# A change to a kernel

A Trainium2 kernel in raw Bass. Each change is traced through the code before it is run; then its result is given, and at the end why.

## The inputs

From the reference program:

~~~python
kernel_name = 'mk_seq_postln_d1_jaxref_r4_309a5f'
~~~

The reference program's inputs, by name, type and shape:

~~~text
L0_attn_x: float32 [8, 512, 256]
L0_attn_in_proj_w: float32 [512, 256]
L0_attn_in_proj_b: float32 [512]
L0_attn_conv_w: float32 [256, 1, 4]
L0_attn_conv_b: float32 [256]
L0_attn_bc_w: float32 [32, 256]
L0_attn_bc_b: float32 [32]
L0_attn_dt_w: float32 [256, 256]
L0_attn_dt_b: float32 [256]
L0_attn_A_log: float32 [256, 16]
L0_attn_D: float32 [256]
L0_attn_out_w: float32 [256, 256]
L0_attn_out_b: float32 [256]
L0_attn_ln_g: float32 [256]
L0_attn_ln_b: float32 [256]
L0_ffn_router_weight: float32 [8, 256]
L0_ffn_router_bias: float32 [8]
L0_ffn_gate_up_proj: float32 [8, 1024, 256]
L0_ffn_gate_up_proj_bias: float32 [8, 1024]
L0_ffn_down_proj: float32 [8, 256, 512]
L0_ffn_down_proj_bias: float32 [8, 256]
~~~

## The kernel

This version passes the check below. Parts that the changes do not touch are left out, as marked.

~~~python
from contextlib import ExitStack
import numpy as np
import concourse.bass as bass
from concourse import mybir
F32 = mybir.dt.float32
F32R = mybir.dt.float32r
BF16 = mybir.dt.bfloat16
U32 = mybir.dt.uint32
I32 = mybir.dt.int32
ALU = mybir.AluOpType
ACT = mybir.ActivationFunctionType
AX = mybir.AxisListType
P = 128
SEQS, LEN, D = 8, 512, 256
TOKENS = SEQS * LEN
STATE, TAPS = 16, 4
HALVES = D // P
CHPG = P // STATE
GROUPS = D // CHPG
SLOTS = STATE
TT = LEN // P
EPS = 1e-5
E, TOPK, INNER = 8, 4, 512
# ... lines 24 to 30 left out
CH = INNER // P
# ... lines 32 to 40 left out
    def at(self, d):
        return Seq(self.half, self.off + d)
class Round:
    FIRST, LAST = -1, SEQS + 1
    def __init__(self, seq, like):
        self.s, self.like = seq, like
# ... lines 47 to 52 left out
        self.last = like == Round.LAST
    def blocks(self):
        d, a, c = self.d, self.a, self.c
        scanning, over = d and self.b, d and not self.b
        return (["tr0", "tr1", "rt"] * d + ["in0", "in1"] * a + ["cnt"] * scanning + ["o0", "o1"] * c + ["cnt"] * over
                + ["cv0", "cv1", "dt0", "dt1", "bc", "in2", "in3"] * a)
    def block(self, name):
        start = sum(len(Round(Seq(0, i), i).blocks()) for i in range(Round.FIRST, self.like))
        k = start + self.blocks().index(name)
        return k % 2, k // 2 + 1
ROUNDS = [Round(Seq(0, i), i) for i in range(Round.FIRST, Round.LAST + 1)]
def constants():
# ... lines 65 to 69 left out
    c["ident"] = p[:, None] == col[None, :]
# ... lines 71 to 75 left out
    c["slot"] = np.broadcast_to(np.arange(TOPK)[:, None], (P, TOPK, E))
# ... lines 77 to 82 left out
assert EARLY_SEQS * LEN * TOPK - E * (TILE - 1) > (EARLY - 1) * TILE
TILES = TOKENS * TOPK // TILE + E
# ... lines 85 to 106 left out
FIRST_SMALL = (("ident", P), ("rate", GROUPS), ("b_bc", 2), ("b_or_c", 2), ("b_in", 4), ("b_conv", HALVES),
               ("b_dt", HALVES), ("skip", HALVES), ("taps", HALVES, TAPS))
SMALL = FIRST_SMALL + (("wr", KD, E), ("lower", E, E), ("upper", E, E), ("slot", TOPK, E), ("queue", E),
# ... lines 110 to 113 left out
def build(nc, ctx, ins, out):
# ... lines 115 to 123 left out
    def ps(name, cols, at=ctx):
# ... lines 125 to 127 left out
    bc_rows = nc.dram_tensor("bc_rows", [2, STATE, 2, LEN], F32).ap()
# ... lines 129 to 133 left out
    small = sb("small", sum(int(np.prod(shape)) for _, *shape in SMALL))
    at, small_parts = 0, {}
    for name, *shape in SMALL:
        small_parts[name] = part(small, at, *shape)
        at += int(np.prod(shape))
    (ident, raw_rate, b_bc, b_or_c, b_in, b_conv, b_dt, skip, tap, wr, lower, upper, slot, c_queue, c_spill, token,
     ln_g, ln_b, b_router) = small_parts.values()
    FIRST_COLS = sum(int(np.prod(shape)) for _, *shape in FIRST_SMALL)
# ... lines 142 to 153 left out
    expo = sb("expo", HALVES, LEN)
    rest = sb("rest", HALVES, LEN)
# ... lines 156 to 162 left out
    spot = sb("spot", TT, TOPK, E)
    spot_sum = sb("spot_sum", TT, TOPK)
    index = [sb(f"index{i}", TT * TOPK, dt=U32) for i in range(2)]
    last_index = sb("last_index", TT * TOPK, dt=U32)
# ... lines 167 to 174 left out
    taps = sb("taps", HALVES * TAPS, P, at=one)
# ... lines 176 to 182 left out
    A = KD * LEN
    xt = part(first_raw, 0, KD, LEN)
    xpad = part(first_raw, 2 * A, HALVES, TAPS - 1 + LEN)
    relu = part(first_raw, A, HALVES, LEN)
    xc = [sb(f"xc{i}", HALVES, LEN, at=one) for i in range(2)]
    sg = [sb(f"sg{i}", HALVES, LEN, at=one) for i in range(2)]
    RING, AHEAD = 4, 6
    SKEW = 14
    bc = [part(tile, SKEW, 2, 2, LEN).bitcast(F32) for tile in (first_wh, first_wl)]
    bc += [part(sb(f"bc{i}", 4 * LEN + 16, at=one), SKEW, 2, 2, LEN) for i in range(2, RING)]
    bc_out = sb("bc_out", LEN, at=one)
# ... lines 194 to 196 left out
    dt = [sb(f"dt{i}", HALVES, LEN, at=one) for i in range(2)]
    decay = [sb(f"decay{i}", 2, LEN, at=one) for i in range(AHEAD)]
    state = [sb(f"state{i}", 2, LEN, at=one) for i in range(4)]
    read = sb("read", 4, 2, LEN, at=one)
    w = sb("w", KD, NW, at=one)
    before = sb("before", P, dt=BF16, at=one)
# ... lines 203 to 206 left out
    y = part(y_or_rows, 0, HALVES, LEN)
# ... lines 208 to 218 left out
    x1t = sb("x1t", KD, LEN, at=one)
# ... lines 220 to 226 left out
    p_u = ps("p_u", HALVES * LEN, at=pone)
    p_bu = ps("p_bu", 2 * LEN, at=pone)
    p_y = [ps(f"p_y{i}", LEN, at=pone) for i in range(2)]
# ... lines 230 to 234 left out
    s_silu, s_exp, s_log, s_sg, s_rest, s_sum, s_dt, s_u = (
        sem(n) for n in ("s_silu", "s_exp", "s_log", "s_sg", "s_rest", "s_sum", "s_dt", "s_u"))
    s_put = [sem(f"s_put{i}") for i in range(2)]
    s_rep = [sem(f"s_rep{i}") for i in range(RING)]
    s_order, s_decay, s_bu, s_state, s_read, s_added = (
        sem(n) for n in ("s_order", "s_decay", "s_bu", "s_state", "s_read", "s_added"))
# ... lines 241 to 243 left out
    s_offset, s_t, s_less = sem("s_offset"), sem("s_t"), sem("s_less")
# ... lines 245 to 257 left out
    first_loads.append((small[:, 0:FIRST_COLS], ins["small"][:, 0:FIRST_COLS]))
    loads = [(w[:, k, DT_:NW], ins["weights"][k, :, DT_:NW]) for k in range(KD)]
    loads += [(reorder[:, :], ins["pick"]), (small[:, FIRST_COLS:], ins["small"][:, FIRST_COLS:]),
# ... lines 261 to 265 left out
    PAIRS = SLOTS // 2
    def arrived(eng, s, t):
        pair = t // 2
        eng.wait_ge(s_rep[pair % RING], 16 * (PAIRS // RING * s.n + pair // RING + 1))
    def row_of(t, which):
        return bc[t // 2 % RING][:, t % 2, which, :]
    def of_state(t, which):
        return row_of(t, which).unsqueeze(1).broadcast_to([P, HALVES, LEN])
    def halves_done(s, t):
        return HALVES * (SLOTS * s.n + t + 1)
    def flat(ap):
        return ap.rearrange("p a b -> p (a b)")
    def full(eng, r, name):
        bank, n = r.block(name)
        eng.wait_ge(bank_full[bank], n)
        return p_bank[bank], bank_read[bank]
    c_tile, past = part(flat(expo[:, :, :]), 0, PLANNED, E), part(flat(expo[:, :, :]), PLANNED * E, 2, PLANNED, E)
    t_expert, t_start, t_row, t_valid = (rest[:, 0, PLANNED * i:PLANNED * (i + 1)] for i in range(4))
    one_row, used, full_e, early_upto, early_first, tiles_e, done, upto, first, start_e = (
        rest[:, 1, E * i:E * (i + 1)] for i in range(10))
    pairs_f = rest[:, 1, 10 * E:10 * E + 1]
# ... lines 287 to 291 left out
    raw_w.append(sb("raw_w1", W_ALL, at=two))
    wh.append(sb("wh1", NWE, dt=F32R, at=two))
    wl.append(sb("wl1", NWE, dt=F32R, at=two))
    bias = [sb(f"bias{i}", 2, CH, at=two) for i in range(2)]
# ... lines 296 to 328 left out
    s_wh, s_wl, s_bias = sem("s_wh"), sem("s_wl"), sem("s_bias")
# ... lines 330 to 334 left out
    def list_tiles(dve, steps, lo, hi, upto, first, start):
# ... lines 336 to 342 left out
        dve.tensor_reduce(expert, up, AX.X, ALU.add)
# ... lines 344 to 347 left out
        yield from steps.step(dve.tensor_reduce(begin, down, AX.X, ALU.add))
        dve.tensor_scalar(expert, expert, float(QUEUE), float(-E * QUEUE), ALU.mult, ALU.add)
        yield from steps.step(dve.tensor_tensor(row, tile[:, :, 0], begin, ALU.subtract))
        yield from steps.step(dve.tensor_scalar(row, row, float(TILE), None, ALU.mult))
        yield from steps.step(dve.tensor_tensor(row, row, expert, ALU.add))
        yield from steps.step(dve.tensor_tensor(row, row, valid, ALU.mult))
        yield from steps.step(dve.tensor_scalar(row, row, float(E * QUEUE), None, ALU.add))
        yield from steps.step(dve.tensor_copy(row_i[:, lo:hi], row))
        dve.memset(scrap[:, 0:1], 0.0).then_inc(s_tables, 1)
    def plan_early(dve, steps):
# ... lines 358 to 363 left out
        yield from steps.step(dve.tensor_tensor_scan(early_upto[:, :], one_row[:, :], full_e[:, :], 0.0, ALU.mult, ALU.add))
# ... lines 365 to 367 left out
    def plan_rest(dve, steps):
        dve.tensor_scalar(done[:, :], early_first[:, :], -1.0, float(EARLY), ALU.mult, ALU.add)
        yield from steps.step(dve.tensor_tensor(used[:, :], base[:, :], c_queue[:, :], ALU.subtract))
        dve.tensor_scalar(done[:, :], done[:, :], 0.0, None, ALU.max)
        yield from steps.step(dve.tensor_scalar(used_i[:, :], used[:, :], float(TILE - 1), None, ALU.add))
# ... lines 373 to 376 left out
        yield from steps.step(dve.tensor_tensor_scan(upto[:, :], one_row[:, :], tiles_e[:, :], float(EARLY), ALU.mult, ALU.add))
        yield from steps.step(dve.tensor_tensor(first[:, :], upto[:, :], tiles_e[:, :], ALU.subtract))
        dve.tensor_scalar(pairs_f[:, :], upto[:, E - 1:E], -1.0, None, ALU.add)
# ... lines 380 to 389 left out
        at = slice(part * GU // 2, (part + 1) * GU // 2) if part < 2 else slice(GU, NWE)
        act.activation(wh[t.p][:, at], raw_w[t.p][:, at], ACT.Copy).then_inc(s_wh, 1)
    def rest_of_weights(dve, t, part):
        dve.wait_ge(s_wh, 3 * t.n + 1 + part)
        if part == 0:
            after(dve, s_gu, CH * (t.n - 1))
        if part == 2:
            after(dve, s_down, CH * (t.n - 1))
        at = slice(part * GU // 2, (part + 1) * GU // 2) if part < 2 else slice(GU, NWE)
        last = dve.tensor_tensor(wl[t.p][:, at], raw_w[t.p][:, at], wh[t.p][:, at].bitcast(F32), ALU.subtract)
        if part > 0:
            last.then_inc(s_wl, 1)
    def transpose_tile(pe, t):
        pe.wait_ge(s_rows[t.p], 16 * (t.use + 1))
        after(pe, s_xl, KD * t.n)
        for k in range(KD):
            for a in range(SUBS):
                mm = pe.transpose(p_x[k][:, a * P:(a + 1) * P], xq[t.p][:, a, k * P:(k + 1) * P], ident[:, :])
            mm.then_inc(s_tr, 1)
    AHEAD_OF_LOOP = CH
    def up_projection(pe, t, i):
        n = CH * t.n + i
        if i == 0:
            pe.wait_ge(s_xl, KD * (t.n + 1))
            pe.wait_ge(s_wl, 2 * t.n + 1)
        after(pe, s_up, n - 1)
        for to, at in ((p_g[i % 2], i * P), (p_up[i % 2], INNER + i * P)):
# ... lines 417 to 422 left out
    def read_gate(act, t, i):
# ... lines 424 to 428 left out
        act.activation(gate_v[i % 2][:, :], p_g[i % 2][:, :], ACT.Silu, bias=bias[t.p][:, 0, i:i + 1], scale=ALPHA)
    def read_up(act, t, i):
        act.activation(up_v[i % 2][:, :], p_up[i % 2][:, :], ACT.Identity, bias=bias[t.p][:, 1, i:i + 1])\
# ... lines 432 to 468 left out
    def read_bias(dve, t):
        dve.wait_ge(s_w[t.p], 16 * (t.use + 1))
        dve.tensor_scalar(bias[t.p][:, 0, :], raw_w[t.p][:, NWE:NWE + CH], ALPHA, None, ALU.mult)
        dve.tensor_scalar(bias[t.p][:, 1, :], raw_w[t.p][:, NWE + CH:NWE + 2 * CH], 1.0, None, ALU.add)
        dve.tensor_copy(b_down[t.p][:, :], raw_w[t.p][:, NWE + 2 * CH:W_ALL]).then_inc(s_bias, 1)
    def load_weights(sp, t):
        expert = sp.value_load(expert_i[0:1, bass.ds(t.n, 1)], min_val=0, max_val=E - 1)
        after(sp, s_wl, 2 * (t.n - 1))
# ... lines 477 to 493 left out
    def pe_stage1(pe):
        pe.wait_ge(s_set_dve, 1)
        for _ in range(WARM):
            pe.matmul(p_y[0][:, :], flat(squares[:, 0:1, 0:P]), flat(squares[:, 0:2, :]), start=True, stop=True)
        pe.wait_ge(s_first, FIRST_SETUP)
        def order_rate():
            pe.wait_ge(s_const, SETUP)
            for h in range(HALVES):
                mm = pe.transpose(p_y[h][0:STATE, 0:P], raw_rate[:, STATE * h:STATE * (h + 1)], ident[:, :])
# ... lines 503 to 512 left out
        def block(r, name):
            bank, n = r.block(name)
            after(pe, bank_read[bank], n - 1)
            return p_bank[bank], bank_full[bank]
# ... lines 517 to 522 left out
        def project(r, m):
            bank, done = block(r, f"in{m}")
# ... lines 525 to 527 left out
        def convolve(r, h, some):
            if r.like == Round.FIRST:
                pe.wait_ge(s_set_dve, 2)
            if 0 in some:
                bank, _ = block(r, f"cv{h}")
                src, n = r.block(f"in{h}")
                pe.wait_ge(bank_read[src], n)
            b, _ = r.block(f"cv{h}")
            for j in some:
                mm = pe.matmul(p_bank[b][:, :], taps[:, TAPS * h + j, :], xpad[:, h, j:j + LEN],
                               start=(j == 0), stop=(j == TAPS - 1))
            if TAPS - 1 in some:
                mm.then_inc(bank_full[b], 1)
        def from_xc(r, name, at, n):
            bank, done = block(r, name)
# ... lines 543 to 545 left out
        def sum_states(s, t):
            n = SLOTS * s.n + t
# ... lines 548 to 551 left out
            pe.wait_ge(s_read, n + 1)
            for h in range(HALVES):
                mm = pe.matmul(p_y[h][:, :], ident[:, :], read[:, t % 4, h, :], start=False, stop=(t == SLOTS - 1))
            mm.then_inc(s_added, 1)
        def project_out(r, b):
            bank, done = block(r, f"o{b}")
# ... lines 558 to 560 left out
            for i in range(2):
# ... lines 562 to 567 left out
                mm = pe.matmul(to, ident[:, :], x[:, 2 * b + i, :], start=False, stop=True)
            mm.then_inc(done, 1)
        def transpose_rows(r, k):
            bank, done = block(r, f"tr{k}")
            s = r.s.at(-2)
            pe.wait_ge(s_x1, s.n + 1)
            for t in range(TT):
                mm = pe.transpose(bank[:, t * P:(t + 1) * P], rows_of_seq(s)[:, t, k * P:(k + 1) * P], ident[:, :])
            mm.then_inc(done, 1)
        def route(r):
            bank, done = block(r, "rt")
            for k in range(KD):
                src, n = r.block(f"tr{k}")
                pe.wait_ge(bank_read[src], n)
            for t in range(TT):
                for k in range(KD):
                    mm = pe.matmul(bank[:, t * E:(t + 1) * E], x1t[:, k, t * P:(t + 1) * P], wr[:, k, :],
                                   start=(k == 0), stop=(k == KD - 1))
            mm.then_inc(done, 1)
        def count(r):
            bank, done = block(r, "cnt")
            pe.wait_ge(s_chosen, r.s.at(-2).n + 1)
            pe.matmul(bank[:, 0:(TT + 1) * E], before[:, :], flat(chosen[:, :, :]), start=True, stop=False,
                      skip_group_check=True)
            for t in range(TT):
                n = TT - t
                mm = pe.matmul(bank[:, (t + 1) * E:(TT + 1) * E], ones[:, :],
# ... lines 595 to 602 stand in the diff
                if r.like == SEQS and t == 1:
                    pe.wait_ge(s_bu, halves_done(r.s, -1))
                    transpose_tile(pe, Seq(0, 0))
                if t < 2 and r.c:
                    sum_states(r.s.at(-1), SLOTS - 2 + t)
                if r.d and t == 0 and r.like < SEQS:
                    transpose_rows(r, 0)
                    transpose_rows(r, 1)
                if r.d and t == 1:
                    route(r)
                if r.last and t == 1:
                    transpose_tile(pe, Seq(0, 1))
                if r.a and t == 2:
                    project(r, 0)
                    project(r, 1)
                if r.d and r.b and t == 2:
                    count(r)
                if r.c and t == 3:
                    project_out(r, 0)
                    project_out(r, 1)
                if r.like == SEQS and t == 4:
                    for i in range(AHEAD_OF_LOOP):
                        if i == 2:
                            count(r)
                        up_projection(pe, Seq(0, 0), i)
                        if i == 2:
# ... lines 629 to 634 stand in the diff
                if r.a and t in (5, 6):
                    half = TAPS // 2 * (t - 5)
                    convolve(r, 1, range(half, half + TAPS // 2))
                if r.like == Round.FIRST and t == 5:
                    order_rate()
                if r.a and t == 8:
                    for i in range(HALVES):
                        from_xc(r, f"dt{i}", DT_ + i * P, P)
                    from_xc(r, "bc", BC, 2 * STATE)
                if r.like == Round.FIRST and t == 9:
                    place_rate()
                if r.a and t in (10, 11):
                    project(r, t - 8)
                if t >= 2 and r.b:
                    if t == 2 and r.like == 0:
                        pe.wait_ge(s_set_dve, SET_DVE)
                    sum_states(r.s, t - 2)
    def act_stage1(act):
        first, second = Seq(0, 0), Seq(0, 1)
        def load_table(func):
            act.activation(table[:, :], table[:, :], func, scale=0.0).then_inc(s_table, 1)
        act.wait_ge(s_set_dve, 1)
# ... lines 657 to 663 left out
        def rate_exp():
            act.wait_ge(s_order, 2)
            act.activation(flat(rate[:, :, :]), p_u[:, 0:GROUPS], ACT.Exp).then_inc(s_set_act, 1)
        def store_in(r, m):
            s = r.s.at(1)
            bank, done = full(act, r, f"in{m}")
            if m == 2:
                after(act, s_y, s.n - 1)
            to = xpad[:, m, TAPS - 1:TAPS - 1 + LEN] if m < 2 else sg[s.p][:, m - 2, :]
            act.activation(to, bank[:, :], ACT.Identity, bias=b_in[:, m:m + 1]).then_inc(done, 1)
        def store_conv(r, h):
            s = r.s.at(1)
            bank, done = full(act, r, f"cv{h}")
            after(act, s_added, SLOTS * (s.n - 2) + 1)
            func = ACT.Silu if r.like == Round.FIRST else ACT.Identity
            act.activation(xc[s.p][:, h, :], bank[:, :], func, bias=b_conv[:, h:h + 1]).then_inc(done, 1)
        def silu(r):
            s = r.s.at(1)
            for name in ("cv0", "cv1"):
                bank, n = r.block(name)
                act.wait_ge(bank_read[bank], n)
            if r.like == Round.FIRST:
                act.activation(table[:, :], table[:, :], ACT.Copy).then_inc(s_silu, 1)
            else:
                act.activation(flat(xc[s.p][:, :, :]), flat(xc[s.p][:, :, :]), ACT.Silu).then_inc(s_silu, 1)
        def silu_gate(r):
            s = r.s.at(1)
            for name in ("in2", "in3"):
                bank, n = r.block(name)
                act.wait_ge(bank_read[bank], n)
            act.activation(flat(sg[s.p][:, :, :]), flat(sg[s.p][:, :, :]), ACT.Silu).then_inc(s_sg, 1)
        def store_dt(r, h):
            bank, done = full(act, r, f"dt{h}")
            if h == 0 and r.b:
                act.wait_ge(s_dt, r.s.n + 1)
            act.activation(relu[:, h, :], bank[:, :], ACT.Relu, bias=b_dt[:, h:h + 1])
            act.activation(expo[:, h, :], bank[:, :], ACT.Abs, bias=b_dt[:, h:h + 1]).then_inc(done, 1)
# ... lines 701 to 717 stand in the diff
            bank, done = full(act, r, "bc")
            if r.b:
                act.wait_ge(s_put[r.s.p], 16 * (r.s.use + 1))
            if r.like == Round.FIRST:
                act.wait_ge(s_set_dve, 3)
            act.activation(bc_out[0:2 * STATE, :], bank[0:2 * STATE, :], ACT.Identity, bias=b_bc2[0:2 * STATE, 0:1])\
               .then_inc(done, 1)
        def decays(s, t):
            after(act, s_state, halves_done(s, t - AHEAD))
            if t == 0:
                act.wait_ge(s_dt, s.n + 1)
            for h in range(HALVES):
                act.activation(decay[(SLOTS * s.n + t) % AHEAD][:, h, 1:LEN], dt[s.p][:, h, 1:LEN], ACT.Exp, scale=rate[:, h, t:t + 1])\
                   .then_inc(s_decay, 1)
        def load_x(r):
            s = r.s
            after(act, s_residual, s.n)
            act.dma_start(x[:, :, :], ins["x"][bass.ds(s.n, 1), :, :].rearrange("s (t p) d -> (s p) t d", p=P))\
               .then_inc(s_x, 16)
        def start_total(r):
            s = r.s.at(-1)
# ... lines 739 to 747 left out
        def variance(r, which):
            s = r.s.at(-1)
            if which == 0:
                for b in range(2):
                    bank, n = r.block(f"o{b}")
# ... lines 753 to 755 left out
            act.activation(neg_16th[:, which, :], row_sum[:, which, :], ACT.Copy, scale=-1.0 / (16 * D))
            act.activation(neg_mean[:, which, :], row_sum[:, which, :], ACT.Copy, scale=-1.0 / D).then_inc(s_mean, 1)
            act.wait_ge(s_mean, 2 * s.n + which + 1)
            for t in range(TT):
                last = act.activation(squares[:, t, :], z[:, t, :], ACT.Square, bias=neg_16th[:, which, t:t + 1],
                                      scale=1.0 / 16, accum_out=var[:, which, t:t + 1])
            last.then_inc(s_var, 1)
        def apply_norm(s, which, to, done):
            act.wait_ge(s_rstd, 2 * s.n + which + 1)
            for t in range(TT):
                last = act.activation(to[:, t, 0:D], z[:, t, :], ACT.Identity, bias=neg_mean[:, which, t:t + 1],
                                      scale=rstd[:, which, t:t + 1])
# ... lines 768 to 777 left out
        def router_exp(r):
            s = r.s.at(-2)
            act.wait_ge(s_rexp, 2 * s.n + 1)
            act.activation(flat(ex[:, :, :]), flat(ex[:, :, :]), ACT.Exp).then_inc(s_rexp, 1)
        DECAYS = {0: (2,), 1: (3,), 2: (4, 5), 3: (6,), 4: (7, 8), 5: (9, 10), 6: (11,), 9: (12,), 10: (13,),
                  12: (14,), 13: (15,)}
        for r in ROUNDS:
            for t in range(SLOTS):
# ... lines 786 to 792 left out
                    copy_product(act, first, 1)
                    for i in (2, 3):
                        read_gate(act, first, i)
                        read_up(act, first, i)
                    for k in range(KD):
                        copy_tile(act, second, k)
                    copy_product(act, first, 2)
                if r.d and t == 3:
                    router_exp(r)
                if r.a and t == 7:
                    store_conv(r, 1)
                    silu(r)
                    if r.b:
                        silu_gate(ROUNDS[ROUNDS.index(r) - 1])
                        load_table(ACT.Exp)
                    if r.like == Round.FIRST:
                        act.wait_ge(s_silu, 1)
                        load_table(ACT.Exp)
                if r.b and not r.a and t == 7:
                    silu_gate(ROUNDS[ROUNDS.index(r) - 1])
                if r.a and t == 9:
                    softplus_exp(r)
# ... lines 815 to 826 stand in the diff
                if r.next_b and r.b and t >= SLOTS - 2:
                    decays(r.s.at(1), t - SLOTS + 2)
                if r.a and r.b and t == 10:
                    softplus_log(r)
                if r.like == SEQS and t == 0:
                    act.wait_ge(s_read, SLOTS * (SEQS - 1) + 4 * RING - 4)
                    for i in range(3):
                        copy_weights(act, first, i)
                if r.last and t == 0:
                    copy_weights(act, second, 1)
                if r.d and t == 0:
                    store_x1t(r, 0)
                    store_x1t(r, 1)
                if r.a and t == 2:
                    store_in(r, 0)
                    store_in(r, 1)
                if r.c and r.b and t == 4:
                    take_out(r, 0)
                    take_out(r, 1)
                if r.a and t == 5:
                    store_conv(r, 0)
                if r.c and r.b and t == 5:
# ... lines 849 to 856 left out
                if r.like == Round.FIRST and t == 7:
# ... lines 858 to 870 left out
    def dve_setup(dve):
# ... lines 872 to 874 left out
        for i in range(HALVES * TAPS):
            dve.tensor_scalar(taps[:, i, :], ident[:, :], tap[:, i // TAPS, i % TAPS:i % TAPS + 1], None, ALU.mult)
        for h in range(2):
            last = dve.memset(xpad[:, h, 0:TAPS - 1], 0.0)
# ... lines 879 to 881 left out
        dve.tensor_reduce(b_bc2[:, :], b_bc[:, :], AX.X, ALU.add).then_inc(s_set_dve, 1)
# ... lines 883 to 885 left out
        for i in range(3):
# ... lines 887 to 889 left out
            steps.then(dve.scalar_tensor_tensor(b_parts[:, :], b_part[:, :], ident[:, i:i + 1], b_parts[:, :],
                                                ALU.mult, ALU.add))
    def dve_setup_rest(dve):
        dve.memset(neg_half[:, :], -0.5)
        for i, value in enumerate((-1.0 / (16 * D), -1.0 / D, EPS)):
            dve.memset(norm_c[:, i, :], value)
        dve.tensor_copy(base[:, :], c_queue[:, :])
        dve.tensor_scalar(lower[:, :, :], lower[:, :, :], -SMALLEST, None, ALU.mult)
        dve.tensor_copy(before[:, :], c_before)
        dve.tensor_copy(ones[:, :], ones_f)
        dve.memset(scrap[:, 2:3], 0.0).then_inc(s_left, 1)
        dve.memset(chosen[:, :, :], 0.0)
        for h in range(HALVES):
            dve.tensor_scalar(skip_w[:, h, :], ident[:, :], skip[:, h:h + 1], None, ALU.mult)
        dve.memset(y_or_rows[:, HALVES * LEN:], 0.0)
        for h in range(2):
            last = dve.memset(rows[h][:, :, :], 0.0)
        last.then_inc(s_set_dve, 1)
        for i in range(AHEAD):
            last = dve.memset(decay[i][:, :, 0:1], 0.0)
        last.then_inc(s_set_dve, 1)
    def negate_rate(dve):
        dve.wait_ge(s_set_act, 2)
        dve.tensor_scalar(rate[:, :, :], rate[:, :, :], -1.0, None, ALU.mult).then_inc(s_set_dve, 1)
    def dve_stage1(dve):
# ... lines 915 to 920 stand in the diff
        def add_log(r):
            s = r.s.at(1)
            dve.wait_ge(s_log, s.n + 1)
            dve.tensor_tensor(flat(relu[:, :, :]), flat(relu[:, :, :]), flat(logp[:, :, :]), ALU.add).then_inc(s_sum, 1)
        def scan_inputs(r):
            s = r.s.at(1)
            dve.wait_ge(s_sum, s.n + 1)
            dve.wait_ge(s_rest, s.n + 1)
            dve.tensor_tensor(flat(dt[s.p][:, :, :]), flat(relu[:, :, :]), flat(rest[:, :, :]),
                              ALU.subtract if r.like == Round.FIRST else ALU.add).then_inc(s_dt, 1)
        def drive(r):
            s = r.s.at(1)
            dve.wait_ge(s_dt, s.n + 1)
            dve.wait_ge(s_silu, s.n + 1)
            after(dve, s_bu, halves_done(s, -1))
            dve.tensor_tensor(p_u[:, :], flat(dt[s.p][:, :, :]), flat(xc[s.p][:, :, :]), ALU.mult).then_inc(s_u, 1)
        def weigh_inputs(s, t, h):
            if t == 0 and h == 0:
                dve.wait_ge(s_u, s.n + 1)
            if h == 0:
                arrived(dve, s, t)
            after(dve, s_state, halves_done(s, t - 2) + h + 1)
            dve.tensor_tensor(p_bu[:, h * LEN:(h + 1) * LEN], p_u[:, h * LEN:(h + 1) * LEN], row_of(t, 0), ALU.mult)\
               .then_inc(s_bu, 1)
        def scan(s, t, h):
            dve.wait_ge(s_bu, halves_done(s, t - 1) + h + 1)
            dve.wait_ge(s_decay, halves_done(s, t - 1) + h + 1)
            if h == 0:
                after(dve, s_read, SLOTS * s.n + t - 3)
            dve.tensor_tensor_scan(state[t % 4][:, h, :], decay[(SLOTS * s.n + t) % AHEAD][:, h, :], p_bu[:, h * LEN:(h + 1) * LEN],
                                   0.0, ALU.mult, ALU.add).then_inc(s_state, 1)
        def gate(r):
            s = r.s.at(-1)
            dve.wait_ge(s_added, SLOTS * (s.n + 1))
# ... lines 955 to 958 left out
        def residual(r):
            s = r.s.at(-1)
            dve.wait_ge(s_scaled, s.n + 1)
            for t in range(TT):
                last = dve.scalar_tensor_tensor(z[:, t, :], z[:, t, :], 1.0, x[:, t, :], ALU.mult, ALU.add,
                                                accum_out=row_sum[:, 1, t:t + 1])
            last.then_inc(s_residual, 1)
        def last_moments(k, which, some, source):
# ... lines 967 to 975 left out
            dve.tensor_scalar(last_mv[:, which, cols, 1], last_mv[:, which, cols, 1], EPS, None, ALU.add)
# ... lines 977 to 979 left out
        def last_norm1(r):
            half = TT // 2
            for b in range(2):
# ... lines 983 to 985 left out
                for t in some:
                    last = dve.scalar_tensor_tensor(z[:, t, :], bank[:, t % 2 * D:(t % 2 + 1) * D], last_neg[:, 0, t:t + 1],
                                                    ln_g[:, :], ALU.add, ALU.mult)
                last.then_inc(done, 1)
            for b in range(2):
                bank, n = r.block(f"o{b}")
                dve.wait_ge(bank_read[bank], n)
                dve.wait_ge(s_last_rstd, b + 1)
                for t in range(half * b, half * (b + 1)):
                    last = dve.scalar_tensor_tensor(z[:, t, :], z[:, t, :], rstd[:, 0, t:t + 1], x[:, t, :], ALU.mult, ALU.add)
            last.then_inc(s_last_z, 1)
        def last_norm2(r):
# ... lines 998 to 1002 left out
            for t in range(TT):
                last = dve.tensor_scalar(rows_of_seq(s)[:, t, 0:D], z[:, t, :], last_neg[:, 1, t:t + 1], rstd[:, 1, t:t + 1],
                                         ALU.add, ALU.mult)
            last.then_inc(s_x1, 1)
        def rank_experts(r, steps):
            s = r.s.at(-2)
            bank, done = full(dve, r, "rt")
            dve.tensor_tensor(lg[:, :, :], bank[:, 0:TT * E].rearrange("p (t e) -> p t e", e=E),
                              b_router[:, :].unsqueeze(1).broadcast_to([P, TT, E]), ALU.add).then_inc(done, 1)
            b, n = r.block("rt")
# ... lines 1013 to 1019 left out
            yield from steps.step(dve.tensor_reduce(rank[:, :, :], cmp[:, :, :, :], AX.X, ALU.add))
            dve.tensor_scalar(chosen[:, 0:TT, :], rank[:, :, :], float(TOPK), None, ALU.is_lt).then_inc(s_chosen, 1)
            dve.tensor_tensor(ex[:, :, :], lg[:, :, :], top[:, :].unsqueeze(2).broadcast_to([P, TT, E]), ALU.subtract)\
               .then_inc(s_rexp, 1)
        def weigh_experts(r, steps):
# ... lines 1025 to 1028 left out
            yield from steps.step(dve.tensor_reduce(den[:, 0, :], ex[:, :, :], AX.X, ALU.add))
            yield from steps.step(dve.reciprocal(den[:, 1, :], den[:, 0, :]))
            dve.tensor_tensor(rows_of_seq(s)[:, :, COL_WEIGHT:COL_WEIGHT + E], ex[:, :, :],
                              den[:, 1, :].unsqueeze(2).broadcast_to([P, TT, E]), ALU.mult)
        def take_counts(r, steps):
            bank, done = full(dve, r, "cnt")
            steps.then(dve.tensor_tensor(place[:, :, :], bank[:, 0:TT * E].rearrange("p (t e) -> p t e", e=E),
                                         base[:, :].unsqueeze(1).broadcast_to([P, TT, E]), ALU.add))
            dve.tensor_tensor(base[:, :], base[:, :], bank[:, TT * E:(TT + 1) * E], ALU.add).then_inc(done, 1)
        def places(r, steps):
            s = r.s.at(-2)
            yield from steps.step(dve.tensor_tensor(spot[:, :, :, :], rank[:, :, :].unsqueeze(2).broadcast_to([P, TT, TOPK, E]),
                                         slot[:, :, :].unsqueeze(1).broadcast_to([P, TT, TOPK, E]), ALU.is_equal))
            yield from steps.step(dve.tensor_tensor(spot[:, :, :, :], spot[:, :, :, :],
                                         place[:, :, :].unsqueeze(2).broadcast_to([P, TT, TOPK, E]), ALU.mult))
            yield from steps.step(dve.tensor_reduce(spot_sum[:, :, :], spot[:, :, :, :], AX.X, ALU.add))
        plan_steps = Steps(dve, s_plan, 0, 0)
        plan = plan_early(dve, plan_steps)
        early, second = Seq(0, 0), Seq(0, 1)
        for r in ROUNDS:
            for t in range(SLOTS):
                if r.like == Round.FIRST and t == 2:
                    dve_setup_rest(dve)
                    make_padding(dve)
                if r.b:
# ... lines 1054 to 1064 stand in the diff
                if r.like == SEQS and t == 3:
                    for k in range(KD):
                        rest_of_tile(dve, early, k)
                    read_bias(dve, early)
                    copy_tokens(dve, early)
                    last_norm1(r)
                    last_norm2(r)
                if r.like == SEQS and t == 10:
                    for i in (0, 1):
                        clip_up(dve, early, i)
                        product_of_chunk(dve, early, i)
                if r.last and t == 2:
                    rest_of_product(dve, early, 0)
                if r.d and t == 3:
                    take_counts(r, route_steps)
                if r.last and t == 3:
                    b, n = r.block("cnt")
                    dve.wait_ge(bank_read[b], n)
                    dve.tensor_copy(base_i[:, :], base[:, :]).then_inc(s_ends, 1)
                    rest_of_product(dve, early, 1)
                    rest_of_weights(dve, second, 0)
                    rest_of_weights(dve, second, 1)
                    for k in range(KD):
                        rest_of_tile(dve, second, k)
                    for i in (2, 3):
                        clip_up(dve, early, i)
                        product_of_chunk(dve, early, i)
                    rest_of_product(dve, early, 2)
                if r.d and t == 6:
                    weave(weigh_experts(r, route_steps), places(r, route_steps))
                    assert route_steps.k == ROUTE_STEPS
                    dve.tensor_copy(index_of(r.s.at(-2))[:, :], flat(spot_sum[:, :, :])).then_inc(s_index, 1)
                if r.like == Round.FIRST and t == 10:
# ... lines 1098 to 1103 left out
                if r.like == Round.FIRST and t == 13:
# ... lines 1105 to 1107 left out
                if r.a and t == SLOTS - 1:
# ... lines 1109 to 1113 left out
    def pool_stage1(pool):
        pool.wait_ge(s_set_dve, SET_DVE)
        def read_state(s, t):
            n = SLOTS * s.n + t
            pool.wait_ge(s_state, halves_done(s, t))
            after(pool, s_added, n - 3)
            pool.tensor_tensor(read[:, t % 4, :, :], state[t % 4][:, :, :], of_state(t, 1), ALU.mult).then_inc(s_read, 1)
        def softplus_rest(r):
            s = r.s.at(1)
            pool.wait_ge(s_less, s.n)
            pool.tensor_tensor(rest[:, :, :], rest[:, :, :], expo[:, :, :], ALU.add).then_inc(s_rest, 1)
        def power(s, which):
            pool.wait_ge(s_var, 2 * s.n + which + 1)
            pool.tensor_tensor(rstd[:, which, :], var[:, which, :], norm_c[:, 2, :], ALU.add).then_inc(s_eps, 1)
# ... lines 1128 to 1131 left out
                .then_inc(s_rstd, 1)
        def last_power(k, which, some):
            pool.wait_ge(s_last_eps, k + 1)
            pool.tensor_tensor(rstd[:, which, some], last_mv[:, which, some, 1], neg_half[:, some], ALU.pow)\
                .then_inc(s_last_rstd, 1)
        def scale(r):
            s = r.s.at(-1)
            pool.wait_ge(s_normed1, s.n + 1)
            pool.tensor_tensor(z[:, :, :], z[:, :, :], ln_g[:, :].unsqueeze(1).broadcast_to([P, TT, D]), ALU.mult)\
                .then_inc(s_scaled, 1)
        def add_offset(r):
            s = r.s.at(-1)
            pool.wait_ge(s_x, 16 * (s.n + 1))
            pool.tensor_tensor(x[:, :, :], x[:, :, :], ln_b[:, :].unsqueeze(1).broadcast_to([P, TT, D]), ALU.add)\
                .then_inc(s_offset, 1)
        def scatter(s, some):
            if 0 in some:
                pool.wait_ge(s_index, s.n + 1)
                after(pool, s_scrap, s.n)
                pool.tensor_tensor(scrap[:, 1:2], neg_half[:, 0:1], neg_half[:, 0:1], ALU.mult).then_inc(s_scrap, 1)
            for i in some:
                pool.indirect_dma_start(queues, bass.IndirectOffsetOnAxis(ap=index_of(s)[:, i:i + 1], axis=0),
# ... lines 1154 to 1159 stand in the diff
            pool.wait_ge(s_bu, halves_done(r.s, t))
            if r.d and t == 2:
                pool.wait_ge(s_rexp, 2 * r.s.at(-2).n + 1)
            if r.like == SEQS - 1 and t == 2:
                pool.wait_ge(s_tables, 1)
            if r.d and t == 6:
                pool.wait_ge(s_index, r.s.at(-2).n + 1)
            if r.c and t == 8:
                pool.wait_ge(s_residual, r.s.at(-1).n + 1)
            if r.a and t == 12:
                pool.wait_ge(s_dt, r.s.at(1).n + 1)
            if r.a and t == 15:
                pool.wait_ge(s_u, r.s.at(1).n + 1)
        def release_rows(r):
            s = r.s.at(-3)
            pool.wait_ge(s_scat[s.p], 16 * TT * TOPK * (s.use + 1))
            pool.wait_ge(s_total[s.p], 16 * (s.use + 1))
            pool.wait_ge(s_left, s.n + 1)
# ... lines 1178 to 1185 stand in the diff
                    scatter(r.s.at(-3), LATE_SCATTERS[t])
                if r.c and r.b and t == 12:
                    power(r.s.at(-1), 1)
                if r.b:
                    while_scanning(r, t)
                if t == 0 and r.c:
                    read_state(r.s.at(-1), SLOTS - 1)
                if t > 0 and r.b:
                    read_state(r.s, t - 1)
                if r.a and r.b and t == 10:
                    softplus_rest(r)
                if r.d and r.a and t == SLOTS - 1:
# ... lines 1198 to 1213 stand in the diff
                    scale(r)
            if r.last:
                scatter(r.s.at(-2), range(TT * TOPK // 2))
        def scatter_rest():
            scatter(ROUNDS[-1].s.at(-2), range(TT * TOPK // 2, TT * TOPK))
        return scatter_rest
    def sp_stage1(sp):
        def load_sequence(r):
            s = r.s.at(1)
            if r.like > Round.FIRST:
                bank, n = Round(r.s.at(-1), r.like - 1).block("in3")
                sp.wait_ge(bank_full[bank], n)
            sp.dma_start(xt[:, :, :], ins["x_t"][bass.ds(s.n, 1), :, :].rearrange("s (k p) l -> (s p) k l", p=P))\
              .then_inc(s_xt, 16)
        def put(r):
            s = r.s.at(1)
            after(sp, s_read, SLOTS * (s.n - 1))
            bank, n = r.block("bc")
            sp.wait_ge(bank_read[bank], n)
            sp.dma_start(bc_rows[s.p, :, :, :].rearrange("n i l -> i n l"), bc_out[0:2 * STATE, :]).then_inc(s_put[s.p], 16)
        def replicate(s, pair):
            if pair == 0:
                sp.wait_ge(s_put[s.p], 16 * (s.use + 1))
            after(sp, s_read, SLOTS * s.n + 2 * (pair - RING + 1))
            rows_of = bc_rows[s.p, 2 * pair:2 * pair + 2, :, :]
            sp.dma_start(bc[pair % RING][:, :, :, :], rows_of.unsqueeze(0).broadcast_to([P, 2, 2, LEN]))\
              .then_inc(s_rep[pair % RING], 16)
        for i in range(Round.FIRST, SEQS):
            r = Round(Seq(0, i), i)
            if r.like == Round.FIRST:
# ... lines 1244 to 1248 left out
            for pair in range(PAIRS):
                if i == SEQS - 1 and pair == RING:
# ... lines 1251 to 1258 left out
    def last_pair(eng):
        return eng.value_load(pairs_i[0:1, 0:1], min_val=TOKENS * TOPK // TILE // 2 - 1, max_val=TILES // 2 - 1)
# ... lines 1261 to 1271 left out
    def pe_stage2(pe):
        ends = []
        def down_projection(t, i):
            n = CH * t.n + i
            if i == 0:
                if not has_earlier(t):
                    for name in ("rt", "cnt"):
                        bank, k = Round(Seq(0, Round.LAST), Round.LAST).block(name)
                        pe.wait_ge(bank_read[bank], k)
                pe.wait_ge(s_wl, 2 * t.n + 2)
# ... lines 1282 to 1305 left out
    def act_stage2(act):
        ends = []
        def weigh_output(t):
            act.wait_ge(s_share, t.n + 1)
            for a in range(SUBS):
                if a % 2 == 0:
                    act.wait_ge(s_o, 2 * t.n + a // 2 + 1)
                last = act.activation(output_of(t)[:, a, :], output_of(t)[:, a, :], ACT.Copy, scale=share[t.p][:, a:a + 1])
# ... lines 1314 to 1339 left out
    def dve_stage2(dve, plan_steps):
        ends = []
        plan = plan_rest(dve, plan_steps)
        def read_output(t):
            for b in range(2):
                if b == 0:
                    dve.wait_ge(s_down, CH * (t.n + 1))
                dve.scalar_tensor_tensor(output_of(t)[:, 2 * b:2 * b + 2, :], p_o[b][:, :].rearrange("p (a d) -> p a d", d=D),
                                         1.0 / ALPHA, b_down[t.p][:, :].unsqueeze(1).broadcast_to([P, 2, D]),
                                         ALU.mult, ALU.add).then_inc(s_o, 1)
        for t in tiles(dve, ends):
            later = has_earlier(t)
            for i in range(CH):
# ... lines 1353 to 1355 left out
                if isinstance(t.half, int):
                    for _ in range(4):
                        next(plan, None)
                if i == 0 and later:
                    rest_of_weights(dve, t, 2)
# ... lines 1361 to 1367 left out
                if i == 2 and later:
                    rest_of_weights(dve, t.at(1), 0)
                    rest_of_weights(dve, t.at(1), 1)
# ... lines 1371 to 1376 left out
    def pool_stage2(pool, scatter_rest):
        ends = []
        def add_output(t):
# ... lines 1380 to 1386 left out
            for a in range(SUBS):
                pool.indirect_dma_start(total, bass.IndirectOffsetOnAxis(ap=tokens_of(t)[:, a:a + 1], axis=0),
                                        output_of(t)[:, a, :], None, compute_op=ALU.add).then_inc(s_add[t.p], 16)
# ... lines 1390 to 1399 left out
    def sp_stage2(sp):
# ... lines 1401 to 1404 left out
        def scattered(seqs):
            for i in range(2):
                sp.wait_ge(s_scat[i], 16 * TT * TOPK * ((seqs + 1 - i) // 2))
        bank, n = ROUNDS[SEQS - 1].block("in3")
# ... lines 1409 to 1431 left out
    with nc.Block() as block:
        @block.tensor
        def _(pe):
            pe_stage1(pe)
            pe_stage2(pe)
        @block.scalar
        def _(act):
            act_stage1(act)
            act_stage2(act)
        @block.vector
        def _(dve):
            dve_stage2(dve, dve_stage1(dve))
        @block.gpsimd
        def _(pool):
            pool_stage2(pool, pool_stage1(pool))
        @block.sync
        def _(sp):
# ... lines 1449 to 1464 left out
    with nc.Block() as block:
        @block.sync
        def _(sp):
# ... lines 1468 to 1475 left out
        @block.vector
        def _(dve):
            for s in range(SEQS):
# ... lines 1479 to 1487 left out
                dve.tensor_scalar(mv3[:, s, :, 1], mv3[:, s, :, 1], EPS, None, ALU.add)
                dve.tensor_scalar(neg_mean3[:, s, :], mv3[:, s, :, 0], -1.0, None, ALU.mult).then_inc(s_eps3, 1)
        @block.gpsimd
        def _(pool):
# ... lines 1492 to 1496 left out
        @block.scalar
        def _(act):
            for s in range(SEQS):
                act.wait_ge(s_rstd3, s + 1)
                for t in range(TT):
                    last = act.activation(sums[s][:, t, :], sums[s][:, t, :], ACT.Identity,
                                          bias=neg_mean3[:, s, t:t + 1], scale=rstd3[:, s, t:t + 1])
                last.then_inc(s_normed, 1)
def kernel(**inputs):
    import concourse.bacc as bacc
    from concourse.bass_utils import run_bass_kernel_spmd
    i = {k.split("_", 2)[2] if k.startswith("L0_attn") else k[3:]: np.asarray(v) for k, v in inputs.items()}
# ... lines 1509 to 1513 left out
    small = {
# ... lines 1515 to 1522 left out
        "taps": np.ascontiguousarray(i["conv_w"].reshape(HALVES, P, TAPS).transpose(1, 0, 2)),
# ... lines 1524 to 1527 left out
    arrays = {
# ... lines 1529 to 1531 left out
        "small": np.concatenate([small[name].reshape(P, -1) for name, *_ in SMALL], axis=1),
# ... lines 1533 to 1544 left out
    out = nc.dram_tensor("out", (SEQS, LEN, D), F32, kind="ExternalOutput").ap()
# ... lines 1546 to 1548 left out
~~~

## The check

Each version is built for the chip and then run in the instruction-level simulator with its race detector on. The run must end, and the outputs must be finite and agree with the reference within bounds. A version can fail by a data race, a semaphore race, a deadlock, NaN or inf, wrong values, a read of memory that it has not written, or a refusal by the build. The simulator fills memory that was never written with NaN and refuses most reads of bytes that still belong to an earlier tile. The race detector takes semaphore waits and drains, with what follows from them, as order. Queue order serves between TensorE's matmuls and transposes, except in the row-tile case below; on another engine it does not order a compute instruction's write after an earlier compute instruction's read, whatever the distance. It also counts as data races, when nothing orders them, two engines on one PSUM bank and 32-partition quadrant, reads included; two matmuls from different row tiles of one tiling mode into one bank and quadrant; and two Pool instructions in which different Q7 cores both read or both write the same 16 partitions, the cores being counted from each operand's start partition. A wait on an engine's compute instruction covers its earlier compute instructions. Most reads of SBUF or PSUM bytes last written under another tensor's name are refused, padding included.

## Change 1, to the kernel above

~~~diff
--- before.py
+++ after.py
@@ -595,8 +595,13 @@
                                chosen[:, t:t + 1, :].broadcast_to([P, n, E]), start=False, stop=(t == TT - 1),
                                skip_group_check=True)
             mm.then_inc(done, 1)
+        def keep_warm(r, name):
+            bank, _ = block(r, name)
+            pe.matmul(bank[:, :], ident[:, :], small[:, 0:LEN], start=True, stop=True)
         for r in ROUNDS:
             for t in range(SLOTS):
+                if r.like == SEQS - 1 and t >= SLOTS - 3 or r.like == SEQS and t == 3:
+                    keep_warm(ROUNDS[-2], "tr0" if r.like < SEQS else "o0")
                 if r.like == SEQS and t == 0:
                     transpose_rows(r, 0)
                     transpose_rows(r, 1)
@@ -629,6 +634,7 @@
                             transpose_rows(ROUNDS[-1], 0)
                             transpose_rows(ROUNDS[-1], 1)
                 if r.last and t == 4:
+                    keep_warm(r, "cnt")
                     count(r)
                 if r.a and t == 4:
                     convolve(r, 0, range(TAPS))
@@ -701,17 +707,22 @@
         def softplus_exp(r):
             s = r.s.at(1)
             bank, n = r.block("dt1")
+            if r.like == Round.FIRST:
+                store_bc(r)
             act.wait_ge(bank_read[bank], n)
             act.activation(flat(expo[:, :, :]), flat(expo[:, :, :]), ACT.Exp, scale=-1.0).then_inc(s_exp, 1)
+            if r.like == Round.FIRST:
+                return
             store_bc(r)
             act.wait_ge(s_exp, s.n + 1)
             act.activation(flat(rest[:, :, :]), flat(expo[:, :, :]), ACT.Identity, bias=1.0).then_inc(s_t, 1)
-            if r.like > Round.FIRST:
-                act.wait_ge(s_t, s.n + 1)
-                act.activation(flat(rest[:, :, :]), flat(rest[:, :, :]), ACT.Identity, bias=1.0, scale=-1.0).then_inc(s_less, 1)
+            act.wait_ge(s_t, s.n + 1)
+            act.activation(flat(rest[:, :, :]), flat(rest[:, :, :]), ACT.Identity, bias=1.0, scale=-1.0).then_inc(s_less, 1)
         def softplus_log(r):
             if r.d:
                 full(act, r, "rt")
+            if r.like == Round.FIRST:
+                act.wait_ge(s_exp, 1)
             act.activation(flat(logp[:, :, :]), flat(expo[:, :, :]), ACT.Ln, bias=1.0).then_inc(s_log, 1)
         def store_bc(r):
             s = r.s.at(1)
@@ -815,12 +826,14 @@
                     if r.like == Round.FIRST:
                         softplus_log(r)
                         rate_exp()
-                if r.a and t in (11, 12):
+                if r.a and r.b and t in (11, 12):
                     store_in(r, t - 9)
                 if r.like == Round.FIRST and t == SLOTS - 1:
                     act.wait_ge(s_set_dve, SET_DVE)
                     for i in range(2):
                         decays(r.s.at(1), i)
+                    for m in (2, 3):
+                        store_in(r, m)
                 if r.b:
                     for i in DECAYS.get(t, ()):
                         decays(r.s, i)
@@ -915,6 +928,8 @@
         dve_setup(dve)
         def softplus_rest(r):
             s = r.s.at(1)
+            dve.wait_ge(s_exp, s.n + 1)
+            dve.tensor_scalar(flat(rest[:, :, :]), flat(expo[:, :, :]), 1.0, None, ALU.add).then_inc(s_t, 1)
             dve.wait_ge(s_t, s.n + 1)
             dve.scalar_tensor_tensor(flat(rest[:, :, :]), flat(rest[:, :, :]), -1.0, flat(expo[:, :, :]),
                                      ALU.add, ALU.subtract).then_inc(s_rest, 1)
@@ -1054,11 +1069,13 @@
                     for h in range(HALVES):
                         weigh_inputs(r.s, t, h)
                 if r.like == SEQS and t == 2:
-                    dve.wait_ge(s_read, SLOTS * (SEQS - 1) + 4 * (RING - 1))
-                    for i in range(3):
+                    dve.wait_ge(s_read, SLOTS * SEQS)
+                    for i in range(2):
                         rest_of_weights(dve, early, i)
                 if r.c and t == 2:
                     gate(r)
+                if r.like == SEQS and t == 2:
+                    rest_of_weights(dve, early, 2)
                 if r.d and t == 2:
                     route_steps = Steps(dve, s_route, r.s.at(-2).n, ROUTE_STEPS)
                     weave(rank_experts(r, route_steps), *[plan] * (r.like == SEQS - 1))
@@ -1154,6 +1171,7 @@
                                         rows_of_seq(s)[:, i // TOPK, :], None).then_inc(s_scat[s.p], 16)
         SCATTERS = {8: (0, 1, 2), 10: (3,), 12: (4, 5)}
         BEHIND_DRIVE = (6,)
+        NEXT_TO_LAST = {8: range(7)}
         LAST_SCATTERS = {13: range(TT * TOPK)}
         LATE_SCATTERS = {2: (7, 8, 9), 3: (10,), 4: (11, 12), 5: (13,), 6: (14, 15)}
         def while_scanning(r, t):
@@ -1178,8 +1196,9 @@
             pool.tensor_tensor(scrap[:, 2:3], neg_half[:, 0:1], neg_half[:, 0:1], ALU.mult).then_inc(s_left, 1)
         for r in ROUNDS:
             for t in range(SLOTS):
-                if r.d and r.a and t in SCATTERS:
-                    scatter(r.s.at(-2), SCATTERS[t])
+                scatters = NEXT_TO_LAST if r.like == SEQS - 1 else SCATTERS
+                if r.d and r.b and t in scatters:
+                    scatter(r.s.at(-2), scatters[t])
                 if r.like == SEQS and t in LAST_SCATTERS:
                     scatter(r.s.at(-2), LAST_SCATTERS[t])
                 if r.e and r.b and t in LATE_SCATTERS:
@@ -1198,16 +1217,17 @@
                     scatter(r.s.at(-2), BEHIND_DRIVE)
                 if r.e and r.b and t == 9:
                     release_rows(r)
+                if r.like == SEQS and t == 0:
+                    pool.wait_ge(s_wl, 1)
                 if r.c and t == 0:
                     add_offset(r)
                 if r.like == SEQS and t == 0:
-                    scatter(r.s.at(-3), range(0, 3))
+                    scatter(r.s.at(-3), range(7, 12))
                     last_power(0, 0, slice(0, TT // 2))
-                    scatter(r.s.at(-3), range(3, 4))
                     last_power(1, 0, slice(TT // 2, TT))
-                    scatter(r.s.at(-3), range(4, 7))
+                    scatter(r.s.at(-3), range(12, 14))
                     last_power(2, 1, slice(0, TT))
-                    scatter(r.s.at(-3), range(7, TT * TOPK))
+                    scatter(r.s.at(-3), range(14, TT * TOPK))
                 if r.c and r.b and t == 6:
                     power(r.s.at(-1), 0)
                 if r.c and r.b and t == 7:
~~~

### Trace

1. Hunks in order.
- PE: `keep_warm` adds a matmul on `ident` and `small[:, 0:LEN]` into the bank of a named block, at round 7 t=13..15, round 8 t=3 and round 9 t=4.
- ACT: in the first round `softplus_exp` runs `store_bc` first and returns after Exp. `softplus_log` gains a wait on `s_exp`.
- ACT: `store_in` of in2/in3 in the first round moves to t=15, after two `decays`.
- DVE: `softplus_rest` computes `rest = expo + 1` and increments `s_t`.
- DVE, round 8 t=2: the `s_read` wait rises to 128, and weight part 2 moves behind `gate`.
- Pool: `NEXT_TO_LAST` scatters sequence 5 columns 0..6 in round 7. Round 8 scatters 7..15 in new pieces, after a wait on `s_wl`.

2. `keep_warm` banks. Round 7 has blocks tr0, tr1, rt, cnt, o0, o1; round 8 has tr0, tr1, rt, o0, o1, cnt; round 9 has tr0, tr1, rt, cnt. With tr0 of round 7 on bank p, round 7's o0 is on p and so is tr0 of round 8. `after(pe, bank_read[bank], n - 1)` therefore waits for the read of round 7's o0, which ACT's `take_out` does at t=4. By t=13 that is reachable. In round 8, o0 follows tr1 on its bank; `route` at t=1 has already waited for tr1's read. In round 9, cnt also follows tr1, with the same wait. Can the matmul disturb a reader? The true block comes later on the same PE queue with its own `start=True`, and `bank_full` rises only there, so no reader can start early. The bank closes clean.

3. `keep_warm` operands. `small[:, 0:LEN]` needs 512 columns. FIRST_SMALL gives 128+32+2+2+4+2+2+2+8 = 182; wr 16, lower 64, upper 64, slot 32 and queue 8 bring 366, and `ln_g`, `ln_b` add more, as both are D wide (`ln_g` multiplies and `ln_b` is added to `[P, TT, D]` tiles). The slice fits. Are the bytes written under that name? Both loads write `small`, and PE passed `s_const` at SETUP in `order_rate`. DVE rewrites `lower` in `dve_setup_rest`, before increments of `s_set_dve` that PE awaits (`SET_DVE`) in round 0. No later write to `small` is printed. Output is one 2 KiB bank of fp32, and the Trainium skill's PSUM page allows exactly one bank per matmul.

4. First-round softplus on ACT. Can `store_bc` before the dt1 wait hang? Indices are in0=0 … dt0=4, dt1=5, bc=6, in2=7, in3=8. bc needs dt0 read, and Exp already needed `store_dt` to be done before this call, since the same queue waits `bank_read` for dt1 there. `s_set_dve` 3 comes from `dve_setup`. There is no cycle. Ln now reads `expo` after `act.wait_ge(s_exp, 1)`, replacing the wait skipped by the return. The result is ordered.

5. DVE `softplus_rest`, first round only (the Pool has its own function of that name for a and b). It waits `s_exp` ≥ 1, writes `rest`, increments `s_t` to 1, waits 1, then forms (rest−1)−expo. The formula equals the old one, and `ALU.subtract` in `scan_inputs` still fits. Does `s_t` now have two incrementers that mix? ACT's next increment is in round 0, after `decays` in the first round waited `s_dt` ≥ 1. That increment follows `s_rest`, which follows the DVE's `s_t`. So ACT's wait for 2 can be met only by its own increment in round 0, and DVE's wait for 1 only by DVE. `s_less` was never incremented in the first round, and Pool's wait at s=1 still asks for 1, which round 0 supplies. The later ACT overwrites of `expo` and `rest` come after `s_dt`, so the new DVE reads are covered.

6. Moved `store_in`. Rounds 0..6 have both a and b, so they keep t=11,12; the first round has a only and gets t=15. Before it, `decays` wait `s_dt` 1 and SET_DVE. Does either depend on in2/in3 being read? `s_dt` needs Exp, Ln and the DVE; PE's in2 (bank 1, after dt1) and in3 (bank 0, after bc) do not wait for their own read. PE next needs them in round 0 at t=2. The increments on each bank stay in order (dt1 then in2, bc then in3). `silu_gate` comes at round 0 t=7. SP's `load_sequence` waits `bank_full`, a PE increment. This leaves no hang.

7. Round 8 DVE and Pool. DVE waits `s_read` ≥ 16·8 = 128. Pool's `read_state(r.s.at(-1), 15)` stands in the loop before the new `pool.wait_ge(s_wl, 1)`, so 128 arrives first; it needs `s_added` from round 7 only. DVE then does parts 0 and 1, waiting `s_wh` 1 and 2. ACT copies those in round 8 at t=0 after `s_read` ≥ 124, and its raw weights come from SP. Part 1 raises `s_wl` to 1 and frees Pool. Could ACT's copies need Pool's `add_offset`, which now sits behind that wait? The printed lines of `copy_weights` and its `s_read` gate show no such need, and the few lines before it at that place are left out. `gate` waits `s_added` 128, which PE supplies at t=1. Part 2 then raises `s_wl` to 2; PE's waits of 1 and 2 keep their meaning. The raised `s_read` also covers `wl[0]` over `bc[1]`, whose last reads are t=10 and 11.

8. Scatters. Sequence 5: 7 in round 7, then 7..11, 12..13 and 14..15 give 16 in all. `r.d and r.b` holds for rounds 2..7, and only round 7 takes the new table. `s_index` ≥ 6 comes from DVE in round 7 t=6. Sequence 4's last pieces are at round 7 t=6, ahead of t=8, so the `s_scrap` order stands. Can early increments of `s_scat[1]` satisfy a wait meant for sequences 1 and 3? `release_rows` in round 6 waited for 512 on Pool before, so the count reached 512 without sequence 5. The index and rows of sequence 5 are complete at `s_index`. The rows of sequence 7 are written in `last_norm2`; its opening waits are left out, and the last scatters follow `last_power(2)` as before. The early gathers concern tiles planned before sequence 5's counts are taken at t=3, so its rows go elsewhere.

9. Weighing. The riskiest changes are the Pool wait on `s_wl`, a possible cycle, closed by `read_state` standing before it, and the shared `s_t`, closed by `s_dt`. The new bank writes are closed by `after(pe, bank_read[bank], n - 1)`. No fault is found, so a pass is forecast, with some doubt left by the unprinted lines.

Verdict before the run: it passes the check (chance of passing: 86 in 100).

### Result

The version passed the check.

## Why change 1 passed

A near version failed with a data race:

~~~text
RaceCondition: Single-core race (core 0)
WRITE(raw_w1) without proper synchronization with prior op READ(taps) which is PE instruction #744, but this WRITE is only synchronized with PE instructions through #735. The current op is SDMA packets on HWDGE queue of SP (qSPDynamicHW) engines 0,1,2,3,4,5,6,7,8,9,10,11,12,13,14,15 (#91 on engine 0).
Prior Instruction I-1135 :  PE Matmult wait:S[bank_read1]>=56 out=[dt.float32@p_bank1_set:[[512, 128], [1, 512]]] in=[dt.float32@taps_set:[[1024, 128], [1, 512]], dt.float32@small_set:[[922, 128], [1, 128]]] start_tensor_calc=True stop_tensor_calc=True tile_size=(128, 128) tile_position=(0, 0) 
[cut]
~~~

From that version to this one:

~~~diff
--- before.py
+++ after.py
@@ -598,5 +598,5 @@
         def keep_warm(r, name):
             bank, _ = block(r, name)
-            pe.matmul(bank[:, :], ident[:, :], flat(taps[:, 0:TAPS, :]), start=True, stop=True)
+            pe.matmul(bank[:, :], ident[:, :], small[:, 0:LEN], start=True, stop=True)
         for r in ROUNDS:
             for t in range(SLOTS):
~~~

The likeliest place to break was the source of the 512 columns in `keep_warm`. This version reads `small[:, 0:LEN]`. `small` is made by `sb("small", ...)` without `at=one`, and the message gives it 922 columns, so 512 fit.

The near version read `flat(taps[:, 0:TAPS, :])`. `taps` is made with `at=one`, and `raw_w1` with `at=two`; the message shows that a load into `raw_w1` lands on the bytes of `taps`. The printed uses of `taps` on PE end with `convolve`, which runs only under `r.a`, so up to round 6.

The message's wait `S[bank_read1]>=56` identifies the call. Round 8 starts at block 110; its o0 is block 113, so bank 1, n = 57, and `after(pe, bank_read[bank], n - 1)` gives 56. That is `keep_warm(ROUNDS[-2], ... "o0")` at round 8, t=3, PE #744. The load was ordered only behind PE #735.

The rule comes from the message: a DMA write must be ordered after every earlier read of those bytes. Reading `small` takes this late read off the bytes of `taps` that the `raw_w1` load overwrites. The lines of the load's own waits are left out.

On a chip. No chip run of this version is shown, and a pass in the simulator leaves that open.

The trace in hindsight. Step 3 decided it, with "No later write to `small` is printed". It did not compare scopes (`at=one` against `at=two`), so the reuse that broke the near version was closed only indirectly.

Recounted: FIRST_SMALL 182, then 366; s_read 128 and 124; 7+5+2+2 = 16 scatters; 512 in `release_rows`; bank 0 for round 7's o0 (block 108) and round 8's tr0 (block 110).

Step 7 rested in part on lines left out before `copy_product`, step 8 on the opening of `last_norm2` and on which sequences the early gathers cover. The pass settles those doubts for the simulator only.

To carry over. When a matmul added only to keep PE busy borrows an operand, check that the operand's tensor is not in a scope whose bytes a later tensor's load reuses, or that this load waits on the added read.
